# A change to a kernel

A Trainium2 kernel in raw Bass. Each change is traced through the code before it is run; then its result is given, and at the end why.

## The inputs

The reference program's inputs, by name, type and shape:

~~~text
L0_attn_x: float32 [16, 512, 256]
L0_attn_norm_w: float32 [256]
L0_attn_norm_b: float32 [256]
L0_attn_in_proj_w: float32 [1288, 256]
L0_attn_conv_w: float32 [768, 4]
L0_attn_conv_b: float32 [768]
L0_attn_dt_bias: float32 [8]
L0_attn_A_log: float32 [8]
L0_attn_D: float32 [8]
L0_attn_rms_w: float32 [512]
L0_attn_out_proj_w: float32 [256, 512]
L0_ffn_tile_sigs: float32 [8, 256]
L0_ffn_W: float32 [8, 256, 256]
L0_ffn_b: float32 [8, 256]
~~~

## The kernel

This version passes the check below. Parts that the changes do not touch are left out, as marked.

~~~python
import concourse.bass as bass
from concourse import mybir
from contextlib import ExitStack
import numpy as np
P = 128
SEQS, SEQ, DM = 16, 512, 256
TOK = SEQS * SEQ
NCH = TOK // P
CPS = SEQ // P
KT = DM // P
H, HD, NST = 8, 64, 128
DI = H * HD
# ... lines 13 to 15 left out
TAPS = 4
E = 8
FT = NCH + E
EPS = 1e-5
WS = 64.0
PARTS = 3
def program(nc, x, norm_w, norm_b, in_proj_w, conv_w, conv_b, dt_bias, A_log, D, rms_w, out_proj_w,
            tile_sigs, ffn_W, ffn_b, out):
    fp32, fp16, bf16, i32 = mybir.dt.float32, mybir.dt.float16, mybir.dt.bfloat16, mybir.dt.int32
    ACT, ALU, AX = mybir.ActivationFunctionType, mybir.AluOpType, mybir.AxisListType
# ... lines 26 to 29 left out
    x_g = x.rearrange("b (c p) d -> b p c d", p=P)
    out_g = out.rearrange("b (c p) d -> b p c d", p=P)
    ctx = ExitStack()
    with ctx:
        def sem(name):
            return ctx.enter_context(nc.semaphore(name))
        def sbuf(stack, name, shape, dt=fp32):
            return stack.enter_context(nc.sbuf_tensor(name, shape, dt))
        bankL = ctx.enter_context(nc.psum_tensor("bankL", [P, 2 * 512], fp32))
        bank = [ctx.enter_context(nc.psum_tensor(f"bank{i}", [P, 512], fp32)) for i in range(6)]
# ... lines 40 to 51 left out
        norm_st = sbuf(ctx, "norm_st", [P, NCH, 2])
        dt_all = sbuf(ctx, "dt_all", [P, NCH, H])
        w_all = sbuf(ctx, "w_all", [P, NCH, H])
        ea_all = sbuf(ctx, "ea_all", [P, NCH, H])
        tot_all = sbuf(ctx, "tot_all", [P, NCH, H])
        pos_all = sbuf(ctx, "pos_all", [P, NCH], i32)
        epsc = sbuf(ctx, "epsc", [P, 1])
        mhalf = sbuf(ctx, "mhalf", [P, 8])
        ffn_stack = ExitStack()
        fw = sbuf(ffn_stack, "ffn_w", [P, 2, KT, E, DM], fp16)
        fb = sbuf(ffn_stack, "ffn_b", [P, E, DM], fp16)
        te = sbuf(ffn_stack, "tile_expert", [P, FT], i32)
# ... lines 64 to 66 left out
        pre_stack = ExitStack()
        xn_all = sbuf(pre_stack, "xn_all", [P, NCH, DM])
        sd_all = sbuf(pre_stack, "sd_all", [P, NCH, 2 * H])
        mhi = sbuf(pre_stack, "mhi", [P, KT, 2 * H], fp16)
        mlo = sbuf(pre_stack, "mlo", [P, KT, 2 * H], fp16)
        dtb = sbuf(pre_stack, "dtb", [P, H])
        a_bc = sbuf(pre_stack, "a_bc", [P, H])
        nwb = sbuf(pre_stack, "nwb", [P, 2, KT])
        rev = sbuf(pre_stack, "rev", [P, E])
        tri = sbuf(pre_stack, "tri", [P, P])
        suf = sbuf(pre_stack, "suf", [P, P])
        ones = sbuf(pre_stack, "ones", [P, P])
# ... lines 79 to 84 stand in the diff
        worow = sbuf(w_stack, "worow", [P, KT, DI])
        rmsw = sbuf(w_stack, "rmsw", [P, ZT])
        sig = sbuf(w_stack, "sig", [P, DM])
# ... lines 88 to 106 stand in the diff
        keep = sbuf(p2_stack, "keep", [P, E, NCH])
        sm = sbuf(p2_stack, "sm", [P, 6, NCH])
        smi = sbuf(p2_stack, "smi", [P, E], i32)
        sx = sbuf(p2_stack, "sx", [P, 2, CPS, DM])
        idx = sbuf(p2_stack, "idx", [P, 2, CPS], i32)
        p2_stack.close()
        pre_stack.close()
# ... lines 114 to 124 left out
        S = sbuf(ctx, "S", [P, DI])
# ... lines 126 to 133 left out
        xin = sbuf(ctx, "xin", [P, 2, CPS, DM])
        gin = sbuf(ctx, "gin", [P, 2, CPS, DM])
        gidx = sbuf(ctx, "gidx", [P, 2, CPS], i32)
        xn = sbuf(ctx, "xn", [P, CPS, DM])
        fo = sbuf(ctx, "fo", [P, 2, DM])
        ob = sbuf(ctx, "ob", [P, CPS, DM])
# ... lines 140 to 146 stand in the diff
        setup_done, zero_written, z_ready = sem("setup_done"), sem("zero_written"), sem("zeros_ready")
        x_loaded = [sem(f"x_loaded{r}") for r in range(4)]
        aggr_go, scatter_go, gather_go = sem("aggr_go"), sem("scatter_go"), sem("gather_go")
        stats, aggr, var_ready, rs_ready, x1_ready, xn_ready = (
            sem(n) for n in ("stats_done", "aggr_done", "var_ready", "rs_ready", "x1_ready", "xn_ready"))
        T_done, hi_ready, lo_ready, sc_done, sd_ready = (sem(n) for n in ("T_done", "hi_ready", "lo_ready", "sc_done", "sd_ready"))
        xT_stored = [sem(f"xT_stored{r}") for r in range(2)]
        vstep, softexp_in, softexp_out, a_ready, cs_mm, cs_copied, exps_done = (sem(n) for n in (
            "vstep", "softexp_in", "softexp_out", "a_ready", "cs_mm", "cs_copied", "exps_done"))
        csp_ready, csT_done, csT_evac, cs_stored = (sem(n) for n in ("csp_ready", "csT_done", "csT_evac", "cs_stored"))
        oh_ready, rank_mm, pos_ready = (sem(n) for n in ("oh_ready", "rank_mm", "pos_ready"))
        sx_ready, idx_ready = sem("sx_ready"), sem("idx_ready")
        scattered = [sem(f"scattered{r}") for r in range(2)]
        ft_loaded = [sem(f"ft_loaded{r}") for r in range(4)]
        fT_done, fhi, flo, fmm, fsilu = (sem(n) for n in ("fT_done", "ffn_hi", "ffn_lo", "ffn_mm", "ffn_silu"))
        g_stored = [sem(f"g_stored{r}") for r in range(4)]
        main_const = sem("main_const")
        xT_loaded = [sem(f"xT_loaded{b}") for b in range(2)]
        cs_loaded = [sem(f"cs_loaded{b}") for b in range(2)]
        xin_loaded = [sem(f"xin_loaded{b}") for b in range(2)]
        g_loaded = [sem(f"g_loaded{b}") for b in range(2)]
        inproj_done, inproj_evac, tap0, conv_step, xc_ready, sz_ready = (sem(n) for n in (
            "inproj_done", "inproj_evac", "tap0_ready", "conv_step", "xc_ready", "sz_ready"))
        xsT_done, xsT_evac, L_done, exp_done, B_done, B_evac, G_done = (sem(n) for n in (
            "xsT_done", "xsT_evac", "L_done", "exp_done", "B_done", "B_evac", "G_done"))
        yoff_done, yd_done, snew_done, yT_done, yT_evac, o_done = (sem(n) for n in (
            "yoff_done", "yd_done", "snew_done", "yT_done", "yT_evac", "o_done"))
        X_ready, M_ready, yo_ready, y_raw, S_ready, fin_step = (sem(n) for n in (
            "X_ready", "M_ready", "yo_ready", "y_raw", "S_ready", "fin_step"))
        Xw_ready, xD_ready, Sd_ready, yD_ready, gated, sq_done, ms_ready, rstd_ready, gidx_ready, xn_done = (sem(n) for n in (
            "Xw_ready", "xD_ready", "Sd_ready", "yD_ready", "gated", "sq_done", "ms_ready", "rstd_ready", "gidx_ready", "xn_done"))
        out_stored = sem("out_stored")
# ... lines 179 to 183 left out
        def _(sp):
# ... lines 185 to 187 left out
            sp.dma_start(sig[0:E, :], tile_sigs).then_inc(w_loaded, 16)
            with nc.allow_non_contiguous_dma(reason="small vectors by channel"):
                sp.dma_start(nwb[:, 0, :], norm_w.rearrange("(k p) -> p k", p=P)).then_inc(small_loaded, 16)
                sp.dma_start(nwb[:, 1, :], norm_b.rearrange("(k p) -> p k", p=P)).then_inc(small_loaded, 16)
                sp.dma_start(rmsw[:, :], rms_w.rearrange("(k p) -> p k", p=P)).then_inc(small_loaded, 16)
                sp.dma_start(cw[:, :, :], conv_w.rearrange("(m p) t -> p m t", p=P)).then_inc(small_loaded, 16)
                sp.dma_start(cb[:, :], conv_b.rearrange("(m p) -> p m", p=P)).then_inc(small_loaded, 16)
# ... lines 195 to 212 stand in the diff
                    sp.wait_ge(xn_ready, j + 1)
                    if more:
                        sp.dma_start(xg[:, r, :, :], x_g[j + 4]).then_inc(x_loaded[r], 16)
                    sp.wait_ge(lo_ready, j + 1)
                    sp.dma_start(xT_d[j], xTs[:, r % 2, :, :, :].rearrange("p a k t -> p (a k t)")).then_inc(xT_stored[r % 2], 16)
            with sp.Fori(0, 3) as q:
                first_pass(q, True)
            first_pass(3, False)
            for half in range(2):
# ... lines 222 to 227 stand in the diff
                sp.dma_start(ft[:, r, :], sorted_d[r * P:(r + 1) * P, :]).then_inc(ft_loaded[r], 16)
            def expert_io(q, more):
                for r in range(4):
                    n = 4 * q + r
                    if more:
                        sp.wait_ge(fT_done, n + 1)
# ... lines 234 to 239 left out
            for r in range(4):
                sp.wait_ge(g_stored[r], 16 * (FT // 4))
            for b in range(2):
                sp.wait_ge(xT_stored[b], 16 * (SEQS // 2 + 1))
# ... lines 244 to 246 left out
            def load_rest(s, b):
                sp.dma_start(xin[:, b, :, :], x_g[s]).then_inc(xin_loaded[b], 16)
                src = cs_d.rearrange("r (s t) -> s r t", t=SEQ)[s]
                sp.dma_start(csl[0:PARTS * H, b, :], src).then_inc(cs_loaded[b], 16)
# ... lines 251 to 273 left out
            sp.wait_ge(fin_step, 12 * SEQS)
            sp.dma_start(out_g[SEQS - 1], ob[:, :, :]).then_inc(out_stored, 16)
            sp.wait_ge(out_stored, 16 * SEQS)
        @block.gpsimd
        def _(pool):
            steps = [0]
            def link(ins):
                steps[0] += 1
                ins.then_inc(pstep, 1)
                pool.wait_ge(pstep, steps[0])
# ... lines 284 to 310 left out
            link(pool.iota(rev[:, :], pattern=[[-1, E]], base=E, channel_multiplier=0, allow_small_or_imprecise_dtypes=True))
            for part in range(PARTS):
                link(pool.affine_select(out=blk[:, :, :], in_=blk[:, :, :], compare_op=ALU.not_equal, fill=-1.0, base=-part * H,
                                        pattern=[[-1, H], [0, P]], channel_multiplier=1))
            pool.tensor_copy(ident_b[:, :], ident[:, :]).then_inc(const_ready, 1)
# ... lines 316 to 322 stand in the diff
            for b in range(2):
                pool.wait_ge(xT_stored[b], 16 * (SEQS // 2 + 1))
            pool.memset(keep[:, :, :], 1.0)
            link(pool.iota(t[5][:, 0:FT], pattern=[[1, FT]], base=0, channel_multiplier=0, allow_small_or_imprecise_dtypes=True))
            pool.memset(keep[:, :, 0:1], 0.0).then_inc(const_ready, 1)
            def scatter(q):
                for r in range(2):
                    pool.wait_ge(zero_written, 16 * (FT // 4))
                    pool.wait_ge(sx_ready, 2 * q + r + 1)
                    pool.wait_ge(idx_ready, 2 * q + r + 1)
                    pool.sem_inc(scatter_go, 1)
                    for c in range(CPS):
                        pool.indirect_dma_start(out=sorted_d, out_offset=bass.IndirectOffsetOnAxis(ap=idx[:, r, c:c + 1], axis=0),
                                                in_=sx[:, r, c, :], in_offset=None).then_inc(scattered[r], 16)
            with pool.Fori(0, SEQS // 2) as q:
                scatter(q)
            for r in range(4):
                pool.wait_ge(g_stored[r], 16 * (FT // 4))
            pool.wait_ge(cs_stored, 32)
            pool.memset(vraw[:, :, 0:TAPS - 1], 0.0).then_inc(main_const, 1)
            pool.memset(csl[:, :, :], 1.0).then_inc(main_const, 1)
            def x_products(s, c):
# ... lines 345 to 348 left out
                if c < CPS - 1:
                    pool.tensor_tensor(Xw[:, c % 2, :].rearrange("p (h d) -> p h d", d=HD), xs3, hb(w_of(w_all, n)), ALU.mult).then_inc(Xw_ready, 1)
                pool.tensor_tensor(xD[:, c % 2, :].rearrange("p (h d) -> p h d", d=HD), xs3, hb(D_bc[:, :]), ALU.mult).then_inc(xD_ready, 1)
                if c in (1, 2):
                    pool.wait_ge(S_ready, 3 * s + c)
                    pool.tensor_tensor(Sd[:, :].rearrange("p (h d) -> p h d", d=HD), S[:, :].rearrange("p (h d) -> p h d", d=HD),
                                       hb(w_of(tot_all, n)), ALU.mult).then_inc(Sd_ready, 1)
            def root(n, c):
                pool.wait_ge(sq_done, n + 1)
                pool.tensor_tensor(ms[:, c:c + 1], ssq[:, c:c + 1], epsc[:, :], ALU.add).then_inc(ms_ready, 1)
                pool.wait_ge(ms_ready, n + 1)
                pool.tensor_tensor(rstd[:, c:c + 1], ms[:, c:c + 1], mhalf[:, 0:1], ALU.pow).then_inc(rstd_ready, 1)
            def gather(s, b, chunks, fin):
                if chunks[0] == 0:
                    if fin is not None:
                        pool.wait_ge(fin_step, fin)
                    pool.tensor_copy(gidx[:, b, :], pos_all[:, bass.ts(s, CPS)]).then_inc(gidx_ready, 1)
                    pool.wait_ge(gidx_ready, s + 1)
                    pool.sem_inc(gather_go, 1)
                for c in chunks:
                    pool.indirect_dma_start(out=gin[:, b, c, :], out_offset=None, in_=gate_d,
                                            in_offset=bass.IndirectOffsetOnAxis(ap=gidx[:, b, c:c + 1], axis=0)).then_inc(g_loaded[b], 16)
            def main(s, b, first, more):
                for c in range(CPS):
# ... lines 373 to 376 left out
                    if c > 0:
                        pool.tensor_tensor(y[:, c % 2, :], y[:, c % 2, :], xD[:, c % 2, :], ALU.add).then_inc(yD_ready, 1)
# ... lines 379 to 382 left out
                    pool.tensor_tensor(y[:, c % 2, :], y[:, c % 2, :], sz[:, b, c, :], ALU.mult).then_inc(gated, 1)
# ... lines 384 to 398 left out
        def _(act):
            n = 0
            for k in range(KT):
                for m, (c0, cn) in enumerate(wcols):
                    act.wait_ge(wtr_done, n + 1)
                    act.activation(wT[:, k, c0:c0 + cn], bank[n % 2][:, 0:cn], ACT.Copy).then_inc(wtr_evac, 1)
                    n += 1
            act.wait_ge(small_loaded, 16 * 8)
            for kc in range(ZT):
                act.wait_ge(wtr_done, n + 1)
                act.activation(wo[:, kc, :], bank[n % 2][:, 0:DM], ACT.Identity, scale=rmsw[:, kc:kc + 1]).then_inc(wtr_evac, 1)
                n += 1
            act.wait_ge(wtr_done, n + 1)
            act.activation(neg[:, :, :], bank[n % 2][:, 0:KT * E].rearrange("p (k e) -> p k e", e=E), ACT.Copy).then_inc(wtr_evac, 1)
            act.activation(a_bc[:, :], a_bc[:, :], ACT.Exp).then_inc(setup_done, 1)
            def highs(q):
                for r in range(4):
                    j = 4 * q + r
                    act.wait_ge(T_done, j + 1)
# ... lines 418 to 446 stand in the diff
                act.wait_ge(fT_done, n + 1)
                act.activation(fxT[:, r % 2, 0, :, :], bank[r % 2][:, 0:DM].rearrange("p (k t) -> p k t", k=KT), ACT.Copy).then_inc(fhi, 1)
            def experts(q, more, first):
                for r in range(4):
                    n = 4 * q + r
# ... lines 452 to 456 left out
                    act.activation(gt[:, r, :], bank[2 + r % 2][:, 0:DM], ACT.Silu, scale=1.0 / WS).then_inc(fsilu, 1)
# ... lines 458 to 463 left out
            for r in range(4):
                act.wait_ge(g_stored[r], 16 * (FT // 4))
            def evac(s, b, u, first):
                act.wait_ge(inproj_done, 10 * s + u + 1)
                if u < XT:
                    if not first:
                        act.wait_ge(conv_step, 18 * s)
                    act.activation(vraw[:, u, TAPS - 1:], bank[u % 2][:, :], ACT.Identity, bias=xbias[:, u:u + 1], scale=1.0 / WS).then_inc(inproj_evac, 1)
                    act.wait_ge(inproj_evac, 10 * s + u + 1)
                    act.activation(xc[:, b, u, :], vraw[:, u, TAPS - 1:], ACT.Identity, bias=cb[:, u:u + 1],
                                   scale=cw[:, u, TAPS - 1:TAPS]).then_inc(tap0, 1)
                elif u < XT + 2:
                    act.activation(sz[:, b, u - XT, :], bank[u % 2][:, :], ACT.Copy, scale=1.0 / WS).then_inc(inproj_evac, 1)
                else:
                    act.activation(sz[:, b, u - XT, :], bank[u % 2][:, :], ACT.Silu, scale=1.0 / WS).then_inc(inproj_evac, 1)
# ... lines 479 to 484 left out
            def front(n, c):
                act.wait_ge(L_done, n + 1)
                act.activation(Em[:, c % 2, :, :].rearrange("p h l -> p (h l)"), bankL[:, :], ACT.Exp).then_inc(exp_done, 1)
                act.wait_ge(xsT_done, n + 1)
                act.activation(xsT[:, c % 2, :], bank[2][:, :], ACT.Copy).then_inc(xsT_evac, 1)
            def main(s, b, first, more, more2):
                for c in range(CPS):
# ... lines 492 to 502 left out
                    act.activation(xn[:, c, :], xin[:, b, c, :], ACT.Identity, bias=st_of(norm_st, n, 1), scale=st_of(norm_st, n, 0)).then_inc(xn_done, 1)
                    act.wait_ge(gated, n + 1)
                    act.activation(ysq[:, :], y[:, c % 2, :], ACT.Square, scale=float(DI ** -0.5), accum_out=ssq[:, c:c + 1]).then_inc(sq_done, 1)
                    act.wait_ge(yT_done, n + 1)
                    act.activation(yT[:, :, :].rearrange("p k t -> p (k t)"), bank[2][:, :], ACT.Copy).then_inc(yT_evac, 1)
# ... lines 508 to 521 left out
            main(SEQS - 2, 0, False, True, False)
            main(SEQS - 1, 1, False, False, False)
        @block.vector
        def _(dve):
            steps = [0]
            def wl(ins):
# ... lines 528 to 543 stand in the diff
            last.then_inc(nb_ready, 1)
            wl(nc.vector.tensor_scalar(nw64[:, :], nwb[:, 0, :], WS, None, ALU.mult))
            dve.wait_ge(wtr_evac, 2 * NW)
            for k in range(KT):
                wl(nc.vector.tensor_scalar(wz[:, 0, k, :], wT[:, k, :], nw64[:, k:k + 1], None, ALU.mult))
                wl(nc.vector.scalar_tensor_tensor(wz[:, 1, k, :], wT[:, k, :], nw64[:, k:k + 1], wz[:, 0, k, :], ALU.mult, ALU.subtract))
# ... lines 550 to 553 left out
            wl(nc.vector.tensor_copy(mhi[:, :, E:2 * E], wz[:, 0, :, DPROJ - H:DPROJ]))
            wl(nc.vector.tensor_copy(mlo[:, :, E:2 * E], wz[:, 1, :, DPROJ - H:DPROJ]))
            dve.wait_ge(bias_mm, 1)
            wl(nc.vector.tensor_copy(zbias[0:64, :], bank[2][0:64, :]))
            wl(nc.vector.tensor_tensor(zbias[32:64, :], bank[2][32:64, :], zbias[32:64, :], ALU.subtract))
            wl(nc.vector.tensor_copy(xbias[:, :], bank[3][:, 0:XT]))
# ... lines 560 to 598 stand in the diff
                ins.then_inc(vstep, 1)
                dve.wait_ge(vstep, vs[0])
            c3 = lambda a: a.rearrange("p (c h) -> p c h", h=H)
            bc = lambda a: a.unsqueeze(1).to_broadcast([P, NCH, H])
            dve.wait_ge(sd_ready, SEQS)
            for b in range(2):
                dve.wait_ge(xT_stored[b], 16 * (SEQS // 2 + 1))
# ... lines 606 to 611 stand in the diff
            link(nc.vector.tensor_tensor(t[1][:, :], t[1][:, :], t[2][:, :], ALU.mult))
            link(nc.vector.tensor_tensor(t[2][:, :], t[1][:, :], t[1][:, :], ALU.mult))
            link(nc.vector.tensor_scalar(t[3][:, :], t[2][:, :], 1.0 / 15, None, ALU.mult))
            for k in (13, 11, 9, 7, 5, 3):
                link(nc.vector.scalar_tensor_tensor(t[3][:, :], t[3][:, :], 1.0 / k, t[2][:, :], ALU.add, ALU.mult))
            link(nc.vector.scalar_tensor_tensor(t[3][:, :], t[3][:, :], 1.0, t[1][:, :], ALU.add, ALU.mult))
# ... lines 618 to 623 stand in the diff
            top = -65536
            part = lambda k: csp[:, :, k * H:(k + 1) * H]
            link(nc.vector.tensor_scalar(t[3][:, :].bitcast(i32), t[2][:, :].bitcast(i32), top, None, ALU.bitwise_and))
            nc.vector.tensor_copy(part(0), c3(t[3][:, :]))
            link(nc.vector.tensor_tensor(t[3][:, :], t[2][:, :], t[3][:, :], ALU.subtract))
            link(nc.vector.tensor_scalar(t[4][:, :].bitcast(i32), t[3][:, :].bitcast(i32), top, None, ALU.bitwise_and))
            nc.vector.tensor_copy(part(1), c3(t[4][:, :]))
# ... lines 631 to 677 stand in the diff
                    dve.wait_ge(fhi, n + 1)
                    nc.vector.tensor_tensor(fxT[:, r % 2, 1, :, :], bank[r % 2][:, 0:DM].rearrange("p (k t) -> p k t", k=KT),
                                            fxT[:, r % 2, 0, :, :], ALU.subtract).then_inc(flo, 1)
            with dve.Fori(0, FT // 4) as q:
                lows(q)
            for r in range(4):
                dve.wait_ge(g_stored[r], 16 * (FT // 4))
            dve.wait_ge(cs_stored, 32)
# ... lines 686 to 688 left out
            def conv(s, b, g, part):
                for tap, i in ((1, 0), (1, 1), (2, 0), (2, 1), (3, 0), (3, 1))[3 * part:3 * part + 3]:
# ... lines 691 to 695 left out
                    nc.vector.scalar_tensor_tensor(xc[:, b, m, :], vraw[:, m, TAPS - 1 - tap:TAPS - 1 - tap + SEQ],
                                                   cw[:, m, TAPS - 1 - tap:TAPS - tap], xc[:, b, m, :], ALU.mult, ALU.add).then_inc(conv_step, 1)
            def finish(s, b, c):
# ... lines 699 to 708 left out
                nc.vector.scalar_tensor_tensor(fo[:, i, :], bank[5][:, 0:DM], rstd[:, c:c + 1], xn[:, c, :], ALU.mult, ALU.add).then_inc(fin_step, 1)
                dve.wait_ge(fin_step, 3 * n + 1)
                nc.vector.tensor_tensor(fo[:, i, :], fo[:, i, :], gin[:, b, c, :], ALU.mult).then_inc(fin_step, 1)
                dve.wait_ge(fin_step, 3 * n + 2)
                nc.vector.tensor_tensor(ob[:, c, :], fo[:, i, :], xin[:, b, c, :], ALU.add).then_inc(fin_step, 1)
            h3 = lambda a: a.rearrange("p (h d) -> p h d", d=HD)
            hb = lambda a: a.unsqueeze(2).to_broadcast([P, H, HD])
            def front(n, c):
                dve.wait_ge(exp_done, n + 1)
                dve.wait_ge(B_done, n + 1)
                nc.vector.scalar_tensor_tensor(Em[:, c % 2, :, :], Em[:, c % 2, :, :], 1.0, bank[3][:, 0:P].unsqueeze(1).to_broadcast([P, H, P]),
                                               ALU.min, ALU.mult).then_inc(M_ready, 1)
                nc.vector.tensor_copy(BT[:, :], bank[3][:, P:2 * P]).then_inc(B_evac, 1)
                dve.wait_ge(xsT_evac, n + 1)
                nc.vector.tensor_tensor(h3(Xdt[:, c % 2, :]), h3(xsT[:, c % 2, :]), hb(w_of(dt_all, n)), ALU.mult).then_inc(X_ready, 1)
            def main(s, b, first, more):
                for c in range(CPS):
                    n = 4 * s + c
                    if c > 0:
                        dve.wait_ge(yoff_done, 3 * s + c)
                        nc.vector.tensor_tensor(h3(yo[:, :]), h3(bank[5][:, :]), hb(w_of(ea_all, n)), ALU.mult).then_inc(yo_ready, 1)
# ... lines 730 to 772 left out
        def _(pe):
            mm, tr = nc.tensor.matmul, nc.tensor.transpose
            pe.wait_ge(const_ready, 1)
# ... lines 776 to 795 left out
            for k in range(KT):
                mm(bank[2][:, :], nbrep[:, k, :], wT[:, k, 0:DI], start=(k == 0), stop=(k == KT - 1))
            for m in range(XT):
                for k in range(KT):
                    mm(bank[3][:, m:m + 1], wT[:, k, DI + m * P:DI + (m + 1) * P], nwb[:, 1, k:k + 1], start=(k == 0), stop=(k == KT - 1))
            for k in range(KT):
# ... lines 802 to 824 stand in the diff
            last.then_inc(cs_mm, 1)
            pe.wait_ge(csp_ready, 1)
            for g in range(8):
                if g >= 2:
                    pe.wait_ge(csT_evac, g - 1)
# ... lines 830 to 839 stand in the diff
                    last = tr(bank[r % 2][:, k * P:(k + 1) * P], ft[:, r, k * P:(k + 1) * P], ident[:, :])
                last.then_inc(fT_done, 1)
            def experts(q, more, first):
                for r in range(4):
                    n = 4 * q + r
# ... lines 845 to 996 left out
def st_of(a, n, k):
    return a[:, bass.ds(n, 1), k:k + 1].rearrange("p o k -> p (o k)") if not isinstance(n, int) else a[:, n, k:k + 1]
def row_of(a, n):
    return a[:, bass.ds(n, 1), :].rearrange("p o d -> p (o d)") if not isinstance(n, int) else a[:, n, :]
# ... lines 1001 to 1015 left out
~~~

## The check

Each version is built for the chip and then run in the instruction-level simulator with its race detector on. The run must end, and the outputs must be finite and agree with the reference within bounds. A version can fail by a data race, a semaphore race, a deadlock, NaN or inf, wrong values, a read of memory that it has not written, or a refusal by the build. The simulator fills memory that was never written with NaN and refuses most reads of bytes that still belong to an earlier tile. The race detector takes semaphore waits and drains, with what follows from them, as order. Queue order serves between TensorE's matmuls and transposes, except in the row-tile case below; on another engine it does not order a compute instruction's write after an earlier compute instruction's read, whatever the distance. It also counts as data races, when nothing orders them, two engines on one PSUM bank and 32-partition quadrant, reads included; two matmuls from different row tiles of one tiling mode into one bank and quadrant; and two Pool instructions in which different Q7 cores both read or both write the same 16 partitions, the cores being counted from each operand's start partition. A wait on an engine's compute instruction covers its earlier compute instructions. Most reads of SBUF or PSUM bytes last written under another tensor's name are refused, padding included.

## Change 1, to the kernel above

~~~diff
--- before.py
+++ after.py
@@ -79,6 +79,8 @@
         ones_b = sbuf(pre_stack, "ones_b", [P, P], bf16)
         stri_b = sbuf(pre_stack, "stri_b", [P, P], bf16)
         zrow = sbuf(pre_stack, "zrow", [P, DM * 4])
+        xg = sbuf(pre_stack, "xg", [P, 4, CPS, DM])
+        fstage = sbuf(pre_stack, "fstage", [P, KT, E, DM])
         w_stack = ExitStack()
         wrow = sbuf(w_stack, "wrow", [P, 11, DM])
         wT = sbuf(w_stack, "wT", [P, KT, DPROJ])
@@ -88,19 +90,18 @@
         neg = sbuf(w_stack, "neg", [P, KT, E])
         nbrep = sbuf(w_stack, "nbrep", [P, KT, P])
         nw64 = sbuf(w_stack, "nw64", [P, KT])
-        fstage = sbuf(w_stack, "fstage", [P, E, DM])
         w_stack.close()
         p1_stack = ExitStack()
-        xg = sbuf(p1_stack, "xg", [P, 4, CPS, DM])
         x1g = sbuf(p1_stack, "x1g", [P, 2, CPS, DM])
         xTs = sbuf(p1_stack, "xTs", [P, 2, 2, KT, SEQ], fp16)
-        bst = sbuf(p1_stack, "bst", [P, CPS, 6])
-        mv = sbuf(p1_stack, "mv", [P, CPS, 2])
-        var2 = sbuf(p1_stack, "var2", [P, CPS, 2])
-        rs2 = sbuf(p1_stack, "rs2", [P, CPS, 2])
+        bst = sbuf(p1_stack, "bst", [P, 2, CPS, 6])
+        mv = sbuf(p1_stack, "mv", [P, 2, CPS, 2])
+        var2 = sbuf(p1_stack, "var2", [P, 2, CPS, 2])
+        rs2 = sbuf(p1_stack, "rs2", [P, 2, CPS, 2])
         p1_stack.close()
         p2_stack = ExitStack()
         t = [sbuf(p2_stack, f"t{i}", [P, NCH * H]) for i in range(6)]
+        rt = [sbuf(p2_stack, f"rt{i}", [P, NCH * H]) for i in range(3)]
         csp = sbuf(p2_stack, "csp", [P, NCH, PARTS * H], bf16)
         csT = sbuf(p2_stack, "csT", [PARTS * H, TOK // 2], bf16)
         ohb = sbuf(p2_stack, "ohb", [P, NCH * E], bf16)
@@ -140,7 +141,7 @@
         csl = sbuf(ctx, "csl", [32, 2, SEQ], bf16)
         csr = sbuf(ctx, "csr", [32, 2, H, CPS, P], bf16)
         w_loaded, small_loaded, fw_loaded = sem("w_loaded"), sem("small_loaded"), [sem("fw_loaded0"), sem("fw_loaded1")]
-        fb_loaded = sem("fb_loaded")
+        fb_loaded, fw_split, fstep, fw_ready, st_ready = (sem(n) for n in ("fb_loaded", "fw_split", "ffn_weight_step", "fw_ready", "st_ready"))
         const_ready, pstep = sem("const_ready"), sem("pool_setup_step")
         wtr_done, wtr_evac = sem("wtr_done"), sem("wtr_evac")
         wlink, bias_mm, nb_ready = sem("setup_vector_step"), sem("bias_mm"), sem("nb_ready")
@@ -195,18 +196,13 @@
                 sp.dma_start(dtb[:, :], dt_bias.partition_broadcast(P)).then_inc(small_loaded, 16)
                 sp.dma_start(a_bc[:, :], A_log.partition_broadcast(P)).then_inc(small_loaded, 16)
                 sp.dma_start(D_bc[:, :], D.partition_broadcast(P)).then_inc(small_loaded, 16)
+            for r in range(4):
+                sp.dma_start(xg[:, r, :, :], x_g[r]).then_inc(x_loaded[r], 16)
             for k in range(KT):
-                if k:
-                    sp.wait_ge(wlink, 2)
-                sp.dma_start(fstage[:, :, :], ffn_W[:, k * P:(k + 1) * P, :].rearrange("e p d -> p e d")).then_inc(fw_loaded[k], 16)
-            sp.wait_ge(wlink, 4)
-            sp.dma_start(fstage[0:64, :, :], ffn_b.partition_broadcast(64)).then_inc(fb_loaded, 16)
+                sp.dma_start(fstage[:, k, :, :], ffn_W[:, k * P:(k + 1) * P, :].rearrange("e p d -> p e d")).then_inc(fw_loaded[k], 16)
             sp.wait_ge(z_ready, 1)
             for n in range(FT // 4):
                 sp.dma_start(sorted_d[n * 4 * P:(n + 1) * 4 * P, :].rearrange("(p c) d -> p (c d)", p=P), zrow[:, :]).then_inc(zero_written, 16)
-            sp.wait_ge(setup_done, 2)
-            for r in range(4):
-                sp.dma_start(xg[:, r, :, :], x_g[r]).then_inc(x_loaded[r], 16)
             def first_pass(q, more):
                 for r in range(4):
                     j = 4 * q + r
@@ -222,6 +218,8 @@
                 sp.wait_ge(csT_evac, 4 * (half + 1))
                 sp.dma_start(cs_d[:, half * TOK // 2:(half + 1) * TOK // 2], csT[:, :]).then_inc(cs_stored, 16)
                 sp.wait_ge(cs_stored, 16 * (half + 1))
+            sp.wait_ge(fw_split, 1)
+            sp.dma_start(fstage[0:64, 0, :, :], ffn_b.partition_broadcast(64)).then_inc(fb_loaded, 16)
             for b in range(2):
                 sp.wait_ge(scattered[b], 16 * CPS * SEQS // 2)
             for r in range(4):
@@ -316,7 +314,7 @@
             def roots(q):
                 for r in range(4):
                     pool.wait_ge(var_ready, 4 * q + r + 1)
-                    pool.tensor_tensor(rs2[:, :, :], var2[:, :, :], mhalf[:, :].rearrange("p (c k) -> p c k", k=2), ALU.pow).then_inc(rs_ready, 1)
+                    pool.tensor_tensor(rs2[:, r % 2, :, :], var2[:, r % 2, :, :], mhalf[:, :].rearrange("p (c k) -> p c k", k=2), ALU.pow).then_inc(rs_ready, 1)
             with pool.Fori(0, 4) as q:
                 roots(q)
             pool.wait_ge(sd_ready, SEQS)
@@ -418,29 +416,31 @@
                     act.wait_ge(xT_stored[r % 2], 16 * (2 * q + r // 2 + 1))
                     for k in range(KT):
                         act.activation(xTs[:, r % 2, 0, k, :], bank[2 * (r % 2) + k][:, :], ACT.Copy).then_inc(hi_ready, 1)
+                    act.wait_ge(st_ready, j + 1)
+                    for c in range(CPS):
+                        last = act.activation(row_of(xn_all, 4 * j + c), xg[:, r, c, :], ACT.Identity, bias=st_of(norm_st, 4 * j + c, 1),
+                                              scale=st_of(norm_st, 4 * j + c, 0))
+                    last.then_inc(xn_ready, 1)
             act.sem_inc(xT_stored[0], 16)
             act.sem_inc(xT_stored[1], 16)
             with act.Fori(0, 4) as q:
                 highs(q)
             act.wait_ge(softexp_in, 1)
             act.activation(t[1][:, :], t[1][:, :], ACT.Exp).then_inc(softexp_out, 1)
-            act.wait_ge(cs_copied, 1)
-            act.activation(ea_all[:, :, :].rearrange("p c h -> p (c h)"), t[2][:, :], ACT.Exp).then_inc(exps_done, 1)
-            act.activation(tot_all[:, :, :].rearrange("p c h -> p (c h)"), bank[1][:, :], ACT.Exp).then_inc(exps_done, 1)
-            act.activation(w_all[:, :, :].rearrange("p c h -> p (c h)"), bank[2][:, :], ACT.Exp).then_inc(exps_done, 1)
-            for g in range(8):
-                act.wait_ge(csT_done, g + 1)
-                if g == 4:
-                    act.wait_ge(cs_stored, 16)
-                act.activation(csT[:, (g % 4) * 1024:(g % 4 + 1) * 1024],
-                               bank[3 + g % 2][0:PARTS * H, :].bitcast(bf16), ACT.Copy).then_inc(csT_evac, 1)
             def rows(q, first):
                 for r in range(2):
                     if not first:
                         act.wait_ge(scattered[r], 16 * CPS * q)
                     act.activation(sx[:, r, :, :].rearrange("p c d -> p (c d)"),
                                    xn_all[:, bass.ts(2 * q + r, CPS), :].rearrange("p c d -> p (c d)"), ACT.Copy).then_inc(sx_ready, 1)
+                    if first and r == 0:
+                        act.wait_ge(pos_ready, 1)
+                    act.activation(idx[:, r, :], pos_all[:, bass.ts(2 * q + r, CPS)], ACT.Copy).then_inc(idx_ready, 1)
             rows(0, True)
+            act.wait_ge(cs_copied, 1)
+            act.activation(ea_all[:, :, :].rearrange("p c h -> p (c h)"), t[2][:, :], ACT.Exp).then_inc(exps_done, 1)
+            act.activation(tot_all[:, :, :].rearrange("p c h -> p (c h)"), bank[1][:, :], ACT.Exp).then_inc(exps_done, 1)
+            act.activation(w_all[:, :, :].rearrange("p c h -> p (c h)"), bank[2][:, :], ACT.Exp).then_inc(exps_done, 1)
             with act.Fori(1, SEQS // 2) as q:
                 rows(q, False)
             def split_hi(n, r):
@@ -528,16 +528,7 @@
                 steps[0] += 1
                 ins.then_inc(wlink, 1)
                 dve.wait_ge(wlink, steps[0])
-            for k in range(KT):
-                dve.wait_ge(fw_loaded[k], 16)
-                wl(nc.vector.tensor_scalar(fw[:, 0, k, :, :], fstage[:, :, :], WS, None, ALU.mult))
-                wl(nc.vector.scalar_tensor_tensor(fw[:, 1, k, :, :].rearrange("p e d -> p (e d)"), fstage[:, :, :].rearrange("p e d -> p (e d)"),
-                                                  WS, fw[:, 0, k, :, :].rearrange("p e d -> p (e d)"), ALU.mult, ALU.subtract))
             dve.wait_ge(const_ready, 1)
-            dve.wait_ge(fb_loaded, 16)
-            f2 = lambda a: a.rearrange("p e d -> p (e d)")
-            wl(nc.vector.tensor_scalar(f2(fb[0:64, :, :]), f2(fstage[0:64, :, :]), WS, None, ALU.mult))
-            wl(nc.vector.scalar_tensor_tensor(f2(fb[32:64, :, :]), f2(fstage[32:64, :, :]), WS, f2(fb[32:64, :, :]), ALU.mult, ALU.subtract))
             dve.wait_ge(small_loaded, 16 * 8)
             for k in range(KT):
                 last = nc.vector.tensor_scalar(nbrep[:, k, :], ones[:, :], nwb[:, 1, k:k + 1], WS, ALU.mult, ALU.mult)
@@ -560,39 +551,53 @@
             wl(nc.vector.scalar_tensor_tensor(dtb[:, :], bank[4][:, 0:H], 1.0 / WS, dtb[:, :], ALU.mult, ALU.add))
             dve.wait_ge(setup_done, 1)
             nc.vector.tensor_scalar(a_bc[:, :], a_bc[:, :], -1.0, None, ALU.mult).then_inc(setup_done, 1)
-            def norm(q):
+            def moments(r, q):
+                dve.wait_ge(x_loaded[r], 16 * (q + 1))
+                for c in range(CPS):
+                    last = nc.vector.bn_stats(bst[:, r % 2, c, :], xg[:, r, c, :])
+                last.then_inc(stats, 1)
+            def low(j, r):
+                dve.wait_ge(hi_ready, 2 * (j + 1))
+                for k in range(KT):
+                    last = nc.vector.tensor_tensor(xTs[:, r % 2, 1, k, :], bank[2 * (r % 2) + k][:, :], xTs[:, r % 2, 0, k, :], ALU.subtract)
+                last.then_inc(lo_ready, 1)
+            def scores(j, r):
+                dve.wait_ge(sc_done, j + 1)
+                nc.vector.tensor_copy(sd_all[:, bass.ts(j, CPS), :], bankL[:, (r % 2) * 512:(r % 2) * 512 + CPS * 2 * H].rearrange(
+                    "p (c k) -> p c k", k=2 * H)).then_inc(sd_ready, 1)
+            def norm(q, first, last_q):
                 for r in range(4):
                     j = 4 * q + r
-                    dve.wait_ge(x_loaded[r], 16 * (q + 1))
-                    for c in range(CPS):
-                        last = nc.vector.bn_stats(bst[:, c, :], xg[:, r, c, :])
-                    last.then_inc(stats, 1)
                     dve.wait_ge(stats, j + 1)
                     dve.sem_inc(aggr_go, 1)
                     for c in range(CPS):
-                        last = nc.vector.bn_aggr(mv[:, c, :], bst[:, c, :])
+                        last = nc.vector.bn_aggr(mv[:, r % 2, c, :], bst[:, r % 2, c, :])
                     last.then_inc(aggr, 1)
                     dve.wait_ge(aggr, j + 1)
-                    nc.vector.tensor_scalar(var2[:, :, 0:1], mv[:, :, 1:2], EPS, None, ALU.add)
-                    nc.vector.tensor_scalar(var2[:, :, 1:2], mv[:, :, 1:2], 1.0 + EPS, EPS * EPS, ALU.mult, ALU.add).then_inc(var_ready, 1)
+                    nc.vector.tensor_scalar(var2[:, r % 2, :, 0:1], mv[:, r % 2, :, 1:2], EPS, None, ALU.add)
+                    nc.vector.tensor_scalar(var2[:, r % 2, :, 1:2], mv[:, r % 2, :, 1:2], 1.0 + EPS, EPS * EPS, ALU.mult, ALU.add).then_inc(var_ready, 1)
+                    if r < 3:
+                        moments(r + 1, q)
+                    elif not last_q:
+                        moments(0, q + 1)
+                    lagging = not (first and r == 0)
+                    if lagging:
+                        low(j - 1, (r - 1) % 4)
                     dve.wait_ge(rs_ready, j + 1)
                     for c in range(CPS):
-                        last = nc.vector.tensor_scalar(x1g[:, r % 2, c, :], xg[:, r, c, :], mv[:, c, 0:1], rs2[:, c, 1:2], ALU.subtract, ALU.mult)
+                        last = nc.vector.tensor_scalar(x1g[:, r % 2, c, :], xg[:, r, c, :], mv[:, r % 2, c, 0:1], rs2[:, r % 2, c, 1:2], ALU.subtract, ALU.mult)
                     last.then_inc(x1_ready, 1)
-                    nc.vector.tensor_copy(norm_st[:, bass.ts(j, CPS), 0:1], rs2[:, :, 0:1])
-                    nc.vector.scalar_tensor_tensor(norm_st[:, bass.ts(j, CPS), 1:2], mv[:, :, 0:1], -1.0, rs2[:, :, 0:1], ALU.mult, ALU.mult)
-                    for c in range(CPS):
-                        last = nc.vector.tensor_scalar(row_of(xn_all, 4 * j + c), xg[:, r, c, :], mv[:, c, 0:1], rs2[:, c, 0:1], ALU.subtract, ALU.mult)
-                    last.then_inc(xn_ready, 1)
-                    dve.wait_ge(hi_ready, 2 * (j + 1))
-                    for k in range(KT):
-                        last = nc.vector.tensor_tensor(xTs[:, r % 2, 1, k, :], bank[2 * (r % 2) + k][:, :], xTs[:, r % 2, 0, k, :], ALU.subtract)
-                    last.then_inc(lo_ready, 1)
-                    dve.wait_ge(sc_done, j + 1)
-                    nc.vector.tensor_copy(sd_all[:, bass.ts(j, CPS), :], bankL[:, (r % 2) * 512:(r % 2) * 512 + CPS * 2 * H].rearrange(
-                        "p (c k) -> p c k", k=2 * H)).then_inc(sd_ready, 1)
-            with dve.Fori(0, 4) as q:
-                norm(q)
+                    nc.vector.tensor_copy(norm_st[:, bass.ts(j, CPS), 0:1], rs2[:, r % 2, :, 0:1])
+                    nc.vector.scalar_tensor_tensor(norm_st[:, bass.ts(j, CPS), 1:2], mv[:, r % 2, :, 0:1], -1.0, rs2[:, r % 2, :, 0:1], ALU.mult, ALU.mult).then_inc(st_ready, 1)
+                    if lagging:
+                        scores(j - 1, (r - 1) % 4)
+            moments(0, 0)
+            norm(0, True, False)
+            with dve.Fori(1, 3) as q:
+                norm(q, False, False)
+            norm(3, False, True)
+            low(SEQS - 1, 3)
+            scores(SEQS - 1, 3)
             vs = [0]
             def link(ins):
                 vs[0] += 1
@@ -606,6 +611,13 @@
             link(nc.vector.tensor_scalar(c3(t[0][:, :]), sd_all[:, :, H:2 * H], 1.0 / WS, None, ALU.mult))
             link(nc.vector.tensor_tensor(c3(t[0][:, :]), c3(t[0][:, :]), bc(dtb[:, :]), ALU.add))
             nc.vector.scalar_tensor_tensor(t[1][:, :], t[0][:, :], -1.0, t[0][:, :], ALU.mult, ALU.min).then_inc(softexp_in, 1)
+            sc = sd_all[:, :, 0:E]
+            big = lambda a: a.unsqueeze(2).to_broadcast([P, NCH, E])
+            link(nc.vector.tensor_reduce(sm[:, 0, :], sc, AX.X, ALU.max))
+            link(nc.vector.tensor_tensor(c3(rt[0][:, :]), sc, big(sm[:, 0, :]), ALU.is_ge))
+            link(nc.vector.tensor_tensor(c3(rt[0][:, :]), c3(rt[0][:, :]), bc(rev[:, :]), ALU.mult))
+            link(nc.vector.tensor_reduce(sm[:, 1, :], c3(rt[0][:, :]), AX.X, ALU.max))
+            nc.vector.tensor_tensor(c3(ohb[:, :]), c3(rt[0][:, :]), big(sm[:, 1, :]), ALU.is_equal).then_inc(oh_ready, 1)
             dve.wait_ge(softexp_out, 1)
             link(nc.vector.tensor_scalar(t[2][:, :], t[1][:, :], 2.0, None, ALU.add))
             link(nc.vector.reciprocal(t[2][:, :], t[2][:, :]))
@@ -618,6 +630,32 @@
             link(nc.vector.tensor_scalar(t[0][:, :], t[0][:, :], 0.0, None, ALU.max))
             link(nc.vector.scalar_tensor_tensor(dt_all[:, :, :].rearrange("p c h -> p (c h)"), t[3][:, :], 2.0, t[0][:, :], ALU.mult, ALU.add))
             nc.vector.tensor_tensor(c3(t[0][:, :]), dt_all[:, :, :], bc(a_bc[:, :]), ALU.mult).then_inc(a_ready, 1)
+            dve.wait_ge(rank_mm, 1)
+            dve.wait_ge(const_ready, 2)
+            e3 = lambda a: a.rearrange("p (e c) -> p e c", c=NCH)
+            ec = lambda a: a.rearrange("p (c e) -> p e c", e=E)
+            link(nc.vector.tensor_copy(e3(rt[1][:, :]), ec(bankL[:, 512:1024])))
+            link(nc.vector.tensor_tensor_scan(rt[2][:, :], keep[:, :, :].rearrange("p e c -> p (e c)"), rt[1][:, :], 0.0, ALU.mult, ALU.add))
+            link(nc.vector.tensor_tensor(rt[1][:, :], rt[2][:, :], rt[1][:, :], ALU.subtract))
+            link(nc.vector.tensor_scalar(smi[:, :].unsqueeze(2), e3(rt[2][:, :])[:, :, NCH - 1:NCH], float(P - 1), None, ALU.add))
+            link(nc.vector.tensor_scalar(smi[:, :], smi[:, :], 7, None, ALU.arith_shift_right))
+            link(nc.vector.tensor_copy(sm[:, 2, 0:E], smi[:, :]))
+            link(nc.vector.tensor_tensor_scan(sm[:, 3, 0:E], ones[:, 0:E], sm[:, 2, 0:E], 0.0, ALU.mult, ALU.add))
+            link(nc.vector.tensor_tensor(sm[:, 2, 0:E], sm[:, 3, 0:E], sm[:, 2, 0:E], ALU.subtract))
+            link(nc.vector.tensor_scalar(sm[:, 2, 0:E], sm[:, 2, 0:E], float(P), None, ALU.mult))
+            link(nc.vector.tensor_tensor(c3(rt[0][:, :]), c3(bankL[:, 0:512]), e3(rt[1][:, :]).rearrange("p e c -> p c e"), ALU.add))
+            link(nc.vector.tensor_tensor(c3(rt[0][:, :]), c3(rt[0][:, :]), bc(sm[:, 2, 0:E]), ALU.add))
+            link(nc.vector.tensor_tensor(rt[0][:, :], rt[0][:, :], ohb[:, :], ALU.mult))
+            link(nc.vector.tensor_reduce(sm[:, 4, :], c3(rt[0][:, :]), AX.X, ALU.add))
+            link(nc.vector.tensor_copy(pos_all[:, :], sm[:, 4, :]))
+            tv = rt[2][:, 0:FT // 2 * E].rearrange("p (n e) -> p n e", e=E)
+            for half in range(2):
+                f0 = half * (FT // 2)
+                link(nc.vector.tensor_tensor(tv, t[5][:, f0:f0 + FT // 2].unsqueeze(2).to_broadcast([P, FT // 2, E]),
+                                             sm[:, 3, 0:E].unsqueeze(1).to_broadcast([P, FT // 2, E]), ALU.is_ge))
+                link(nc.vector.tensor_reduce(t[4][:, f0:f0 + FT // 2], tv, AX.X, ALU.add))
+            link(nc.vector.tensor_scalar(t[4][:, 0:FT], t[4][:, 0:FT], float(E - 1), None, ALU.min))
+            nc.vector.tensor_copy(te[:, :], t[4][:, 0:FT]).then_inc(pos_ready, 1)
             dve.wait_ge(cs_mm, 1)
             nc.vector.tensor_copy(t[2][:, :], bank[0][:, :]).then_inc(cs_copied, 1)
             dve.wait_ge(cs_copied, 1)
@@ -631,47 +669,27 @@
             nc.vector.tensor_tensor(part(2), c3(t[3][:, :]), c3(t[4][:, :]), ALU.subtract).then_inc(csp_ready, 1)
             dve.wait_ge(exps_done, 3)
             link(nc.vector.tensor_tensor(w_all[:, :, :], w_all[:, :, :], dt_all[:, :, :], ALU.mult))
-            sc = sd_all[:, :, 0:E]
-            big = lambda a: a.unsqueeze(2).to_broadcast([P, NCH, E])
-            link(nc.vector.tensor_reduce(sm[:, 0, :], sc, AX.X, ALU.max))
-            link(nc.vector.tensor_tensor(c3(t[0][:, :]), sc, big(sm[:, 0, :]), ALU.is_ge))
-            link(nc.vector.tensor_tensor(c3(t[0][:, :]), c3(t[0][:, :]), bc(rev[:, :]), ALU.mult))
-            link(nc.vector.tensor_reduce(sm[:, 1, :], c3(t[0][:, :]), AX.X, ALU.max))
-            nc.vector.tensor_tensor(c3(ohb[:, :]), c3(t[0][:, :]), big(sm[:, 1, :]), ALU.is_equal).then_inc(oh_ready, 1)
-            dve.wait_ge(rank_mm, 1)
-            dve.wait_ge(const_ready, 2)
-            e3 = lambda a: a.rearrange("p (e c) -> p e c", c=NCH)
-            ec = lambda a: a.rearrange("p (c e) -> p e c", e=E)
-            link(nc.vector.tensor_copy(e3(t[1][:, :]), ec(bank[1][:, :])))
-            link(nc.vector.tensor_tensor_scan(t[3][:, :], keep[:, :, :].rearrange("p e c -> p (e c)"), t[1][:, :], 0.0, ALU.mult, ALU.add))
-            link(nc.vector.tensor_tensor(t[1][:, :], t[3][:, :], t[1][:, :], ALU.subtract))
-            link(nc.vector.tensor_scalar(smi[:, :].unsqueeze(2), e3(t[3][:, :])[:, :, NCH - 1:NCH], float(P - 1), None, ALU.add))
-            link(nc.vector.tensor_scalar(smi[:, :], smi[:, :], 7, None, ALU.arith_shift_right))
-            link(nc.vector.tensor_copy(sm[:, 2, 0:E], smi[:, :]))
-            link(nc.vector.tensor_tensor_scan(sm[:, 3, 0:E], ones[:, 0:E], sm[:, 2, 0:E], 0.0, ALU.mult, ALU.add))
-            link(nc.vector.tensor_tensor(sm[:, 2, 0:E], sm[:, 3, 0:E], sm[:, 2, 0:E], ALU.subtract))
-            link(nc.vector.tensor_scalar(sm[:, 2, 0:E], sm[:, 2, 0:E], float(P), None, ALU.mult))
-            link(nc.vector.tensor_tensor(c3(t[0][:, :]), c3(bank[0][:, :]), e3(t[1][:, :]).rearrange("p e c -> p c e"), ALU.add))
-            link(nc.vector.tensor_tensor(c3(t[0][:, :]), c3(t[0][:, :]), bc(sm[:, 2, 0:E]), ALU.add))
-            link(nc.vector.tensor_tensor(t[0][:, :], t[0][:, :], ohb[:, :], ALU.mult))
-            link(nc.vector.tensor_reduce(sm[:, 4, :], c3(t[0][:, :]), AX.X, ALU.add))
-            link(nc.vector.tensor_copy(pos_all[:, :], sm[:, 4, :]))
-            tv = t[3][:, 0:FT // 2 * E].rearrange("p (n e) -> p n e", e=E)
-            for half in range(2):
-                f0 = half * (FT // 2)
-                link(nc.vector.tensor_tensor(tv, t[5][:, f0:f0 + FT // 2].unsqueeze(2).to_broadcast([P, FT // 2, E]),
-                                             sm[:, 3, 0:E].unsqueeze(1).to_broadcast([P, FT // 2, E]), ALU.is_ge))
-                link(nc.vector.tensor_reduce(t[4][:, f0:f0 + FT // 2], tv, AX.X, ALU.add))
-            link(nc.vector.tensor_scalar(t[4][:, 0:FT], t[4][:, 0:FT], float(E - 1), None, ALU.min))
-            nc.vector.tensor_copy(te[:, :], t[4][:, 0:FT]).then_inc(pos_ready, 1)
-            def slots(q, first):
-                for r in range(2):
-                    if not first:
-                        dve.wait_ge(scattered[r], 16 * CPS * q)
-                    nc.vector.tensor_copy(idx[:, r, :], pos_all[:, bass.ts(2 * q + r, CPS)]).then_inc(idx_ready, 1)
-            slots(0, True)
-            with dve.Fori(1, SEQS // 2) as q:
-                slots(q, False)
+            for g in range(8):
+                dve.wait_ge(csT_done, g + 1)
+                if g == 4:
+                    dve.wait_ge(cs_stored, 16)
+                nc.vector.tensor_copy(csT[:, (g % 4) * 1024:(g % 4 + 1) * 1024],
+                                      bank[3 + g % 2][0:PARTS * H, :].bitcast(bf16)).then_inc(csT_evac, 1)
+            fs = [0]
+            def fl(ins):
+                fs[0] += 1
+                ins.then_inc(fstep, 1)
+                dve.wait_ge(fstep, fs[0])
+            for k in range(KT):
+                dve.wait_ge(fw_loaded[k], 16)
+                fl(nc.vector.tensor_scalar(fw[:, 0, k, :, :], fstage[:, k, :, :], WS, None, ALU.mult))
+                last = nc.vector.scalar_tensor_tensor(fw[:, 1, k, :, :].rearrange("p e d -> p (e d)"), fstage[:, k, :, :].rearrange("p e d -> p (e d)"),
+                                                      WS, fw[:, 0, k, :, :].rearrange("p e d -> p (e d)"), ALU.mult, ALU.subtract)
+            last.then_inc(fw_split, 1)
+            dve.wait_ge(fb_loaded, 16)
+            f2 = lambda a: a.rearrange("p e d -> p (e d)")
+            fl(nc.vector.tensor_scalar(f2(fb[0:64, :, :]), f2(fstage[0:64, 0, :, :]), WS, None, ALU.mult))
+            nc.vector.scalar_tensor_tensor(f2(fb[32:64, :, :]), f2(fstage[32:64, 0, :, :]), WS, f2(fb[32:64, :, :]), ALU.mult, ALU.subtract).then_inc(fw_ready, 1)
             def lows(q):
                 for r in range(4):
                     n = 4 * q + r
@@ -802,23 +820,31 @@
                 last = mm(bank[4][:, 0:H], nbrep[:, k, :], wT[:, k, DPROJ - H:DPROJ], start=(k == 0), stop=(k == KT - 1))
             last.then_inc(bias_mm, 1)
             pe.wait_ge(setup_done, 2)
-            def first_pass(q):
+            def scores(j, r):
+                pe.wait_ge(lo_ready, j + 1)
+                for c in range(CPS):
+                    o = (r % 2) * 512 + c * 2 * H
+                    terms = [(xTs[:, r % 2, a, k, c * P:(c + 1) * P], w[:, k, :]) for k in range(KT) for a, w in ((0, mhi), (1, mhi), (0, mlo))]
+                    for i, (lhs, rhs) in enumerate(terms):
+                        last = mm(bankL[:, o:o + 2 * H], lhs, rhs, start=(i == 0), stop=(i == len(terms) - 1))
+                last.then_inc(sc_done, 1)
+            def first_pass(q, first):
                 for r in range(4):
                     j = 4 * q + r
+                    if not (first and r == 0):
+                        scores(j - 1, (r - 1) % 4)
                     pe.wait_ge(x1_ready, j + 1)
                     for c in range(CPS):
                         for k in range(KT):
                             last = tr(bank[2 * (r % 2) + k][:, c * P:(c + 1) * P], x1g[:, r % 2, c, k * P:(k + 1) * P], ident[:, :])
                     last.then_inc(T_done, 1)
-                    pe.wait_ge(lo_ready, j + 1)
-                    for c in range(CPS):
-                        o = (r % 2) * 512 + c * 2 * H
-                        terms = [(xTs[:, r % 2, a, k, c * P:(c + 1) * P], w[:, k, :]) for k in range(KT) for a, w in ((0, mhi), (1, mhi), (0, mlo))]
-                        for i, (lhs, rhs) in enumerate(terms):
-                            last = mm(bankL[:, o:o + 2 * H], lhs, rhs, start=(i == 0), stop=(i == len(terms) - 1))
-                    last.then_inc(sc_done, 1)
-            with pe.Fori(0, 4) as q:
-                first_pass(q)
+            first_pass(0, True)
+            with pe.Fori(1, 4) as q:
+                first_pass(q, False)
+            scores(SEQS - 1, 3)
+            pe.wait_ge(oh_ready, 1)
+            mm(bankL[:, 0:512], stri_b[:, :], ohb[:, :], start=True, stop=True)
+            mm(bankL[:, 512:1024], ones_b[:, :], ohb[:, :], start=True, stop=True).then_inc(rank_mm, 1)
             pe.wait_ge(a_ready, 1)
             for i, m in enumerate((tri, ones, suf)):
                 last = mm(bank[i][:, :], m[:, :], t[0][:, :], start=True, stop=True)
@@ -830,10 +856,8 @@
                 for i in range(8):
                     last = tr(bank[3 + g % 2][0:PARTS * H, :].bitcast(bf16)[:, i * P:(i + 1) * P], csp[:, 8 * g + i, :], ident_b[:, :])
                 last.then_inc(csT_done, 1)
-            pe.wait_ge(oh_ready, 1)
-            mm(bank[0][:, :], stri_b[:, :], ohb[:, :], start=True, stop=True)
-            mm(bank[1][:, :], ones_b[:, :], ohb[:, :], start=True, stop=True).then_inc(rank_mm, 1)
             pe.wait_ge(pos_ready, 1)
+            pe.wait_ge(fw_ready, 1)
             def transposes(n, r, q):
                 pe.wait_ge(ft_loaded[r], 16 * (q + 1))
                 for k in range(KT):
~~~

### Trace

1. Hunks in order.
 - SBUF: `xg` (16 KiB) and `fstage` (now with `KT`, 16 KiB) move to `pre_stack`. `bst`, `mv`, `var2`, `rs2` get two slots. `rt` (3 × 2 KiB) joins `p2_stack`.
 - Semaphores: `fw_split`, `fstep`, `fw_ready`, `st_ready` are added.
 - SP: `xg` loads go first, `fstage` loads lose their `wlink` waits, `setup_done` no longer gates `xg`, and the `ffn_b` load moves after the `cs_d` stores.
 - Pool: `roots` uses slot `r % 2`.
 - Act: writes `xn_all` and `idx`; `rows(0)` precedes the exps; `csT` evacuation leaves.
 - DVE: FFN split moves late, first pass is pipelined, routing moves before the cumsum and onto `rt` and `bankL`, `csT` evacuation arrives.
 - PE: `scores` lags by one, rank matmuls go to `bankL`, and `fw_ready` is awaited.

2. Space. Printed totals: `pre_stack` about 108,784 bytes, `p2_stack` 42,560, the printed ffn buffers 20,768, the printed norm and dt group about 9,000; near 177 KiB together. Lines 40 to 51 and 64 to 66 are left out, so the total cannot be formed; about 31 KiB remains for them. This stays a risk.

3. Early `xg` loads. Does anything older own those bytes? `xg` lies in `pre_stack`, which is open under both `w_stack` and `p1_stack`, so no setup tensor shares them. `bst`, `x1g`, `xTs` do overlap `w_stack`. DVE writes `bst` first in `moments(0, 0)`, after `dve.wait_ge(setup_done, 1)` (Act finished setup) and `dve.wait_ge(bias_mm, 1)` (PE finished `wT` and `nbrep`). DVE's own setup reads are linked by `wl`. Ordered.

4. DVE slots, by hand. j=0: stats 1, aggr into slot 0, `var_ready` 1, then `moments(1, 0)` into bst slot 1, no low, x1, `st_ready` 1. j=1: aggr slot 1, `moments(2, 0)` into bst slot 0. Can that overwrite bst slot 0 while aggr 0 reads? `dve.wait_ge(aggr, 2)` has passed, covering aggr 0. j=2: aggr rewrites mv slot 0, read by x1 and `norm_st` of j=0. `dve.wait_ge(stats, 3)` waits on `moments(2)`, issued in j=1 after those reads, and a wait on an engine's compute instruction covers its earlier compute instructions. Closed.

5. var2 and rs2. var2 slot 0 at j=2 follows Pool's read at j=0, by `rs_ready` ≥ 1 and 2 already awaited. Pool's rs2 slot 0 at j=2 waits `var_ready` ≥ 3, a DVE instruction later than the j=0 `norm_st` reads. No gap.

6. x1g and banks. x1 at j=2 rewrites slot 0, read by PE transposes of j=0; `low(1)` just waited `hi_ready` ≥ 4, which follows T_done 2. Transposes at j=2 write banks 0 and 1; Act's and DVE's reads for j=0 ended before, since PE waits `x1_ready` ≥ 3, issued after `low(1)` and `low(0)`. Act and DVE share a bank in time? `low` waits both `hi_ready` increments first, and Act moves to the other pair next.

7. xTs and bankL. Act at j=2 writes slot 0: `T_done` ≥ 3 lies after PE's `scores(1)`, hence `scores(0)`, and `xT_stored[0]` ≥ 32 means the j=0 store landed. `scores(2)` writes bankL half 0 after `lo_ready` ≥ 3, issued in DVE iteration 3; the half-0 copy `scores(0)` was in iteration 1. At most the other half is being read. Ordered.

8. Circular wait in the pipeline? In iteration j DVE needs T(j-1), which needs x1(j-1): already issued. PE's `scores(j-1)` needs `low(j-1)`, issued before x1(j), which PE needs next. DVE's `scores(j-1)` copy needs `sc_done` j, given before transposes j. `moments(0, q+1)` at j=4q+3 needs the load SP issues at 4q, which requires `xn_ready` 4q+1 and earlier stores through `lo_ready` 4q. All earlier. Last trip: `norm(3, False, True)` skips the fifth load; `low(15)` and `scores(15)` close it, giving `sd_ready` 16. No cycle.

9. `xn_all` on Act. Reload of `xg[:, r]` waits `xn_ready` j+1; Act waited `st_ready`, which covers DVE's x1 and bn_stats. Act then reads `xn_all` in `rows`, written by itself: is that ordered? SP waits `xn_ready` 16 before store 15, DVE waits `xT_stored[1]` at its full count, then `softexp_in`, which Act awaits. That chain orders the write. The formula x·rs + (−mean·rs) equals the old one up to rounding.

10. Routing. PE rank matmuls write both bankL banks after `oh_ready`, later than the last `sd_ready` copy. DVE reads after `rank_mm`. `rt[0]` is read unlinked by `ohb`, but many links precede its rewrite. `t[4]` is read by the `te` copy without a link; the rewrite comes after `dve.wait_ge(cs_copied, 1)`, a later DVE instruction. `tv` uses 288 of 512 elements. `keep` and `t[5]` are covered by `const_ready` ≥ 2.

11. Act order. `rows(0)` stops at `pos_ready`. DVE needs for it `softexp_out` (issued before), `rank_mm`, `const_ready` 2; none needs the exps. Then `cs_copied` and exps follow. Pool's scatter needs sx and idx increments, both from Act; `scattered[r]` at 16·4·q guards reuse of sx and idx. `idx` is an int32 Copy on Act: ScalarE computes in fp32, and slots below 9216 are exact. The Trainium skill does not say that int32 is barred there.

12. `csT` on DVE. PE g ≥ 2 waits `csT_evac` g-1, so bank 3 + g%2 was read. At g=4 DVE waits `cs_stored` 16, which SP issues after `csT_evac` 4. Act meanwhile reads banks 1 and 2, DVE bank 0 then 3 and 4: disjoint. Reading bf16 from PSUM is legal, as the Trainium skill's PSUM page allows VectorE reads of any dtype.

13. FFN split. SP's `ffn_b` load overwrites `fstage[0:64, 0]` after `fw_split`, the last DVE read of both halves. DVE then waits `fb_loaded`; SP reaches it after `csT_evac` 8, already given. The second product reads fw slot 0 behind `fl`. The inputs of the second `fb` product both start at partition 32. PE's `fw_ready` now covers w_all, fw, fb and the evacuated banks 0 to 4 before the experts, replacing what the late `pos_ready` covered.

14. Removed waits: the `wlink` ≥ 2 and ≥ 4 waits protected the single stage, now two; an absolute `wlink` wait in an unseen line would break, but none is printed.

15. Weighing. No printed line yields a fault. The riskiest new access is Act's read of its own `xn_all`, closed by `sp.wait_ge(xn_ready, j + 1)` ahead of the store that DVE awaits. Residual risk is SBUF space and the int32 Copy on Act. The version is expected to pass.

Verdict before the run: it passes the check (chance of passing: 78 in 100).

### Result

The version passed the check.

## Why change 1 passed

A near version failed with a data race:

~~~text
RaceCondition: Single-core race (core 0)
WRITE(mv) without proper synchronization with prior op READ(mv) which is DVE instruction #32, but this WRITE is only synchronized with DVE instructions through #31.
Prior Instruction I-2184 : DVE TensorScalarPtr wait:S[rs_ready]>=1 out=[dt.float32@x1g_set:[[2048, 128], [1, 256]]] in=[dt.float32@xg_set:[[4096, 128], [1, 256]], dt.float32@mv_set:[[8, 128], [1, 1]], dt.float32@rs2_set+1:[[8, 128], [1, 1]]] op0=AluOpType.subtract reverse0=False op1=AluOpType.mult reverse1=False apply_transpose=False is_tensor_scalar_addr=False is_scalar_tensor_tensor=False is_tensor_tensor_scan=False negate_second_output=False 
[cut]
~~~

From that version to this one (the hunks that bear on the fault; 2 others are left out):

~~~diff
--- before.py
+++ after.py
@@ -95,8 +95,8 @@
         x1g = sbuf(p1_stack, "x1g", [P, 2, CPS, DM])
         xTs = sbuf(p1_stack, "xTs", [P, 2, 2, KT, SEQ], fp16)
-        bst = sbuf(p1_stack, "bst", [P, CPS, 6])
-        mv = sbuf(p1_stack, "mv", [P, CPS, 2])
-        var2 = sbuf(p1_stack, "var2", [P, CPS, 2])
-        rs2 = sbuf(p1_stack, "rs2", [P, CPS, 2])
+        bst = sbuf(p1_stack, "bst", [P, 2, CPS, 6])
+        mv = sbuf(p1_stack, "mv", [P, 2, CPS, 2])
+        var2 = sbuf(p1_stack, "var2", [P, 2, CPS, 2])
+        rs2 = sbuf(p1_stack, "rs2", [P, 2, CPS, 2])
         p1_stack.close()
         p2_stack = ExitStack()
@@ -555,5 +555,5 @@
                 dve.wait_ge(x_loaded[r], 16 * (q + 1))
                 for c in range(CPS):
-                    last = nc.vector.bn_stats(bst[:, c, :], xg[:, r, c, :])
+                    last = nc.vector.bn_stats(bst[:, r % 2, c, :], xg[:, r, c, :])
                 last.then_inc(stats, 1)
             def low(j, r):
@@ -572,9 +572,9 @@
                     dve.sem_inc(aggr_go, 1)
                     for c in range(CPS):
-                        last = nc.vector.bn_aggr(mv[:, c, :], bst[:, c, :])
+                        last = nc.vector.bn_aggr(mv[:, r % 2, c, :], bst[:, r % 2, c, :])
                     last.then_inc(aggr, 1)
                     dve.wait_ge(aggr, j + 1)
-                    nc.vector.tensor_scalar(var2[:, :, 0:1], mv[:, :, 1:2], EPS, None, ALU.add)
-                    nc.vector.tensor_scalar(var2[:, :, 1:2], mv[:, :, 1:2], 1.0 + EPS, EPS * EPS, ALU.mult, ALU.add).then_inc(var_ready, 1)
+                    nc.vector.tensor_scalar(var2[:, r % 2, :, 0:1], mv[:, r % 2, :, 1:2], EPS, None, ALU.add)
+                    nc.vector.tensor_scalar(var2[:, r % 2, :, 1:2], mv[:, r % 2, :, 1:2], 1.0 + EPS, EPS * EPS, ALU.mult, ALU.add).then_inc(var_ready, 1)
                     if r < 3:
                         moments(r + 1, q)
@@ -586,8 +586,8 @@
                     dve.wait_ge(rs_ready, j + 1)
                     for c in range(CPS):
-                        last = nc.vector.tensor_scalar(x1g[:, r % 2, c, :], xg[:, r, c, :], mv[:, c, 0:1], rs2[:, c, 1:2], ALU.subtract, ALU.mult)
+                        last = nc.vector.tensor_scalar(x1g[:, r % 2, c, :], xg[:, r, c, :], mv[:, r % 2, c, 0:1], rs2[:, r % 2, c, 1:2], ALU.subtract, ALU.mult)
                     last.then_inc(x1_ready, 1)
-                    nc.vector.tensor_copy(norm_st[:, bass.ts(j, CPS), 0:1], rs2[:, :, 0:1])
-                    nc.vector.scalar_tensor_tensor(norm_st[:, bass.ts(j, CPS), 1:2], mv[:, :, 0:1], -1.0, rs2[:, :, 0:1], ALU.mult, ALU.mult).then_inc(st_ready, 1)
+                    nc.vector.tensor_copy(norm_st[:, bass.ts(j, CPS), 0:1], rs2[:, r % 2, :, 0:1])
+                    nc.vector.scalar_tensor_tensor(norm_st[:, bass.ts(j, CPS), 1:2], mv[:, r % 2, :, 0:1], -1.0, rs2[:, r % 2, :, 0:1], ALU.mult, ALU.mult).then_inc(st_ready, 1)
                     if lagging:
                         scores(j - 1, (r - 1) % 4)
~~~

The change is most fragile where DVE runs ahead: `moments(r + 1, q)` is issued before the x1 products of the same step, so the statistics of step j+1 can be complete while `mv` of step j is still being read. With one slot, step j+1 waits `dve.wait_ge(stats, j + 1)` (value j+2 there), an increment issued before step j's x1 and `norm_st` reads of `mv`, and then rewrites `mv` by `bn_aggr`.

The message shows exactly that: a WRITE of `mv` against a READ by the TensorScalarPtr that writes `x1g` and waits `rs_ready` ≥ 1, which is `x1g` of step 0. The writer is not printed, but only `bn_aggr` writes `mv`, and the first one after that read is step 1's. The write is synchronized only through DVE instruction #31, the read is #32.

`mv[:, r % 2, c, :]` moves that rewrite to step j+2, whose `stats` wait targets `moments` issued in step j+1, after step j's reads. The rule is stated in the check: queue order on DVE does not order a write after an earlier read, and a wait on an engine's compute instruction covers its earlier compute instructions. In the first kernel bn_stats stood after the previous step's reads, so the `stats` wait covered them.

The trace in hindsight. The forecast was right. Step 4 decided it: it places `moments(2)` in step 1, after step 0's reads, so `dve.wait_ge(stats, 3)` covers them before slot 0 of `mv` is rewritten. Step 5 carries this to `var2` and `rs2`.



The pass settles, for the check only, the doubts about SBUF space (step 2), the unseen `wlink` waits (step 14) and the int32 Copy on Act (step 11). Steps 2 and 14 rested on left-out lines. No chip run is shown.

To carry over. When a change issues the next step's statistics before the current step's products on VectorE, check that the wait ahead of each rewrite of a small buffer targets, directly or through a chain of waits, that buffer's last read itself or a compute instruction issued after it on the same engine; if not, see whether a second slot shifts the rewrite to a step whose wait does.
